# A change to a kernel

A Trainium2 kernel in raw Bass. Each change is traced through the code before it is run; then its result is given, and at the end why.

## The inputs

The reference program's inputs, by name, type and shape:

~~~text
L0_attn_a_hidden_states: float32 [2, 2048, 256]
L0_attn_a_Wq: float32 [256, 256]
L0_attn_a_Wk: float32 [256, 256]
L0_attn_a_Wv: float32 [256, 256]
L0_attn_a_Wc: float32 [256, 256]
L0_attn_a_terrace_mix: float32 [64]
L0_attn_a_index_decays: float32 [16, 64]
L0_attn_a_mega_decays: float32 [16]
L0_attn_b_w_gate: float32 [256, 4]
L0_attn_b_w_q: float32 [256, 128]
L0_attn_b_w_k: float32 [4, 256, 128]
L0_attn_b_w_v: float32 [4, 256, 256]
L0_attn_b_w_gk1: float32 [4, 256, 16]
L0_attn_b_w_gk2: float32 [4, 16, 128]
L0_attn_b_b_gk: float32 [4, 128]
L0_attn_b_w_ks: float32 [256, 128]
L0_attn_b_w_vs: float32 [256, 256]
L0_attn_b_w_gk1s: float32 [256, 16]
L0_attn_b_w_gk2s: float32 [16, 128]
L0_attn_b_b_gks: float32 [128]
L0_attn_b_w_g: float32 [256, 256]
L0_attn_b_w_o: float32 [256, 256]
L0_attn_b_norm_w: float32 [64]
L0_ffn_gate_w: float32 [16, 256]
L0_ffn_w_gate: float32 [16, 256, 128]
L0_ffn_w_up: float32 [16, 256, 128]
L0_ffn_w_down: float32 [16, 128, 256]
L0_ffn_ws_gate: float32 [256, 128]
L0_ffn_ws_up: float32 [256, 128]
L0_ffn_ws_down: float32 [128, 256]
~~~

## The kernel

This version passes the check below. Parts that the changes do not touch are left out, as marked.

~~~python
import numpy as np
import concourse.bass as bass
from concourse import mybir
from contextlib import ExitStack
F32 = mybir.dt.float32
BF16 = mybir.dt.bfloat16
U32 = mybir.dt.uint32
ALU = mybir.AluOpType
ACT = mybir.ActivationFunctionType
AX = mybir.AxisListType
ds = bass.ds
P = 128
B, L, D = 2, 2048, 256
T = B * L
KC = D // P
NT = L // P
LN_EPS = 1e-5
H, DH, SEG = 16, 16, 64
R = L // SEG
HH = H // 2
# ... lines 21 to 23 left out
EV = DH + 1
SCALE = float(DH) ** -0.5
Q_PARTS = ((0, 3), (0, 2), (0, 1))
K_REPS = (3, 2, 1)
SLOTS = 6
class Mem:
    def __init__(self, nc, ctx, tag):
        self.nc, self.ctx, self.tag = nc, ctx, tag
        self.sems = []
        ctx.callback(self.clear)
    def sb(self, name, shape, dt=F32):
        return self.ctx.enter_context(self.nc.sbuf_tensor(self.tag + name, shape, dt))
    def ps(self, name, shape, dt=F32):
        return self.ctx.enter_context(self.nc.psum_tensor(self.tag + name, shape, dt))
    def sem(self, name):
        self.sems.append(self.nc.alloc_semaphore(self.tag + name))
        return self.sems[-1]
    def clear(self):
        self.nc.clear_and_free_semaphores(self.sems)
        self.nc.all_engine_barrier()
# ... lines 44 to 48 left out
def make_identity(pool, ident, made):
    pool.memset(ident[:, :], 0.0).then_inc(made, 1)
    pool.wait_ge(made, 1)
    pool.affine_select(out=ident[:, :], in_=ident[:, :], compare_op=ALU.not_equal, fill=1.0, base=0,
# ... lines 53 to 59 stand in the diff
        W = G * P
        NS = T // W
        NSB = L // W
        ORDER = (2, 3, 0, 1)
        TW = SEG + P
        mask32 = m.sb("mask32", [P, TW])
        wqk_s = m.sb("wqk", [P, 2, KC, D])
# ... lines 67 to 74 stand in the diff
        part = m.sb("part", [P, 2, 4, 3, W], BF16)
        rest = m.sb("rest", [P, 2, 4, W])
        kk, vv = m.sb("kk", [P, B, H, NT * DH]), m.sb("vv", [P, B, H, NT * EV])
        p_T = [m.ps(f"T{k}", [P, W]) for k in range(KC)]
        p_qk = [m.ps(f"qk{j}", [P, W]) for j in range(3)]
        p_v = m.ps("v", [P, 2, D])
        p_k = [m.ps(f"k{j}", [P, 2, D]) for j in range(2)]
        tmix, dec = m.sb("tmix", [P, 1]), m.sb("dec", [P, H])
        lam, lam_raw = m.sb("lam", [R, H]), m.sb("lam_raw", [R, H])
        gap, gap_i = m.sb("gap", [R, R]), m.sb("gap_i", [R, R], mybir.dt.int32)
# ... lines 85 to 97 stand in the diff
        def _(sp):
            for n in range(NS):
                if n:
                    sp.dma_start(x_s[:, n, :, :], x[n * W:(n + 1) * W, :].rearrange("(t p) d -> p t d", p=P)
                                 ).then_inc(x_in[n], 16)
# ... lines 103 to 115 stand in the diff
                    for v in range(2):
                        sp.wait_ge(stored[0][v], NSB // 2 * 6 * 16)
                    sp.wait_ge(tok_out[0], NSB * 16)
                    slot = 0
                    for lo, hi in Q_PARTS:
                        for p in range(lo, hi):
                            sp.dma_start(sq[slot * DH:(slot + 1) * DH, 0, :], q_parts[p, 0:DH, :]).then_inc(head_in, 16)
                            slot += 1
                if n == NSB + 2:
                    slot = 0
                    for p, reps in enumerate(K_REPS):
                        for _ in range(reps):
                            sp.dma_start(sk[slot * DH:(slot + 1) * DH, 0, :], k_parts[p, 0:DH, :]).then_inc(head_in, 16)
                            slot += 1
                    sp.dma_start(kh[:, 0, :], k_tok[0, :, :]).then_inc(head_in, 16)
                    sp.dma_start(vh[:, 0, :], v_tok[0, :, :]).then_inc(head_in, 16)
                    sp.dma_start(vs[0:SEG, 0, EV:NT * EV], v_tok[0, SEG:P, 0:(NT - 1) * EV]).then_inc(head_in, 16)
                    sp.dma_start(vs[SEG:P, 0, :], v_tok[0, 0:SEG, :]).then_inc(head_in, 16)
                for i, j in enumerate(ORDER):
                    dst, half = (q_parts, k_parts)[j // 2], j % 2 * P
                    if j < 2:
                        sp.wait_ge(s_full, 4 * n + i + 1)
                        sp.dma_start(q_full[half:half + P, n * W:(n + 1) * W], full[:, u, j, :]).then_inc(stored[b][u], 16)
                        sp.wait_ge(g_p2, 2 * n + j + 1)
                        sp.wait_ge(s_c1, 4 * n + i + 1)
                    else:
# ... lines 142 to 147 stand in the diff
                    sp.wait_ge(s_kk, 2 * n + 2)
                    sp.dma_start(v_tok[b * H:(b + 1) * H, :, t0 * EV:t1 * EV].rearrange("h p n -> p h n"),
# ... lines 150 to 173 stand in the diff
                               pattern=[[-1, TW]], channel_multiplier=1).then_inc(made, 1)
            pool.wait_ge(made, 5)
            pool.memset(mask32[SEG:P, 0:SEG], MASKED).then_inc(made, 1)
            pool.wait_ge(made, 6)
            pool.tensor_copy(identb[:, :], ident[:, :]).then_inc(made, 1)
            for z in range(2):
                ins = pool.tensor_copy(mask[:, z, :].rearrange("p (s c) -> p s c", s=2),
                                       mask32[:, :].unsqueeze(1).to_broadcast([P, 2, TW]))
            ins.then_inc(made, 1)
            pool.wait_ge(made, 8)
            pool.memset(mask[:, 1, 0:SEG], MASKED).then_inc(made, 1)
            pool.wait_ge(cmade, 2)
            pool.memset(vv[:, :, :, :].rearrange("p b h (t e) -> p (b h) t e", e=EV)[:, :, :, DH:EV], 1.0
                        ).then_inc(ones_set, 1)
            for n in range(NS):
                u = n % 2
# ... lines 190 to 202 stand in the diff
                if n:
                    dve.wait_ge(x_in[n], 16)
                for t in range(G):
                    if n == 0:
                        dve.wait_ge(first_in[t], 16)
                    nc.vector.bn_stats(stats[:, n, t, :], x_s[:, n, t, :]).then_inc(s_stat, 1)
# ... lines 209 to 224 stand in the diff
                    dve.wait_ge(stored[(n - 2) // NSB][u], ((n - 2) % NSB // 2 + 1) * 6 * 16)
                for i, j in ((0, 2), (1, 3)):
                    dve.wait_ge(s_full, 4 * n + i + 1)
                    nc.vector.tensor_copy(part[:, u, j, 0, :], full[:, u, j, :]).then_inc(s_c0, 1)
# ... lines 229 to 241 left out
                                            ).then_inc(s_p2, 1)
                if n + 2 < NS:
                    stats_of(n + 2)
                for i, j in ((2, 0), (3, 1)):
# ... lines 246 to 263 stand in the diff
                    act.wait_ge(s_T, n * KC)
                for t in range(G):
                    ins = nc.scalar.activation(hn[:, t, :], x_s[:, n, t, :], ACT.Identity, bias=nbias[:, n, t:t + 1],
                                               scale=rstd[:, n, t:t + 1])
                ins.then_inc(s_hn, 1)
# ... lines 269 to 274 left out
            def keep_full(n, i):
                j = ORDER[i]
                act.wait_ge(s_qk, 4 * n + i + 1)
                if n >= 2 and i == 0:
                    act.wait_ge(stored[(n - 2) // NSB][n % 2], ((n - 2) % NSB // 2 + 1) * 6 * 16)
                    act.wait_ge(s_kT, 2 * (n - 2) + 2)
                nc.scalar.activation(full[:, n % 2, j, :], p_qk[(4 * n + i) % 3][:, :], ACT.Copy,
                                     scale=-SCALE if j < 2 else 1.0).then_inc(s_full, 1)
            def keep_v(n, i):
                b, t0 = n // NSB, n % NSB * G + 2 * i
# ... lines 285 to 287 left out
                nc.scalar.copy(vv[:, b, :, :].rearrange("p h (t e) -> p t h e", e=EV)[:, t0:t0 + 2, :, 0:DH],
                               p_v[:, :, :].rearrange("p t (h e) -> p t h e", h=H)).then_inc(s_vv, 1)
            def keep_k(n, i):
                b, t0 = n // NSB, n % NSB * G + 2 * i
# ... lines 292 to 301 stand in the diff
                if n + 1 < NS:
                    normalise(n + 1)
                keep_full(n, 2)
                keep_full(n, 3)
# ... lines 306 to 325 stand in the diff
            def turn(n):
                pe.wait_ge(s_hn, n + 1)
                if n:
                    pe.wait_ge(s_hT, n * KC)
                for k in range(KC):
                    for t in range(G):
                        ins = nc.tensor.transpose(p_T[k][:, t * P:(t + 1) * P], hn[:, t, k * P:(k + 1) * P], ident[:, :])
# ... lines 333 to 350 left out
            def turn_keys(n, i):
# ... lines 352 to 354 left out
                for t in range(2):
                    at = (2 * i + t) * P
                    for half in range(2):
                        ins = nc.tensor.transpose(p_k[i][:, t, half * P:(half + 1) * P],
                                                  full[:, n % 2, 2 + half, at:at + P], ident[:, :])
# ... lines 360 to 372 left out
CH = 1024
NQ = 4
KK = 3
# ... lines 376 to 382 stand in the diff
        KVW = DH * DH + 1
        NHEAD = B * H
        NG = NHEAD * NQ
# ... lines 386 to 391 stand in the diff
        def blocks(q):
            every = [(s, j, c0, w) for s, t in enumerate(QUADS[q]) for j, (c0, w) in enumerate(chunks(t))]
            small = [[b for b in every if b[3] == w] for w in sorted({b[3] for b in every if b[3] <= CW})]
# ... lines 395 to 418 left out
        kvr, kvn = m.sb("kvr", [P, KVW]), m.sb("kvn", [R, 2, DH * DH])
        den, rden = m.sb("den", [R, 1]), m.sb("rden", [R, 1])
# ... lines 421 to 432 left out
        s_TT, s_TTs, s_O, s_invt, s_Y = m.sem("TT"), m.sem("TTs"), m.sem("OT"), m.sem("inv_t"), m.sem("Y")
        s_P, s_pc, s_pT, s_pTs = m.sem("pcs_mm"), m.sem("pcs_copy"), m.sem("pcsT_mm"), m.sem("pcsT_copy")
        s_kvo, s_KV, s_kvr, s_K2 = m.sem("kvo"), m.sem("KV"), m.sem("kvr"), m.sem("K2")
        s_own, kvc_in, s_keep = m.sem("own"), m.sem("kvc_in"), m.sem("keep")
# ... lines 437 to 440 left out
        def _(sp):
            def load_qk(n):
                u, slot = n % 2, 0
                for lo, hi in Q_PARTS:
                    for part in range(lo, hi):
                        sp.dma_start(sq[slot * DH:(slot + 1) * DH, u, :],
# ... lines 447 to 449 left out
                for part, reps in enumerate(K_REPS):
                    for _ in range(reps):
                        sp.dma_start(sk[slot * DH:(slot + 1) * DH, u, :],
                                     k_parts[part, n * DH:(n + 1) * DH, :]).then_inc(qk_in[u], 16)
                        slot += 1
            def load_kv(n):
                u = n % 2
                sp.dma_start(kh[:, u, :], k_tok[n, :, :]).then_inc(kv_in[u], 16)
                sp.dma_start(vh[:, u, :], v_tok[n, :, :]).then_inc(kv_in[u], 16)
                sp.dma_start(vs[0:SEG, u, EV:NT * EV], v_tok[n, SEG:P, 0:(NT - 1) * EV]).then_inc(kv_in[u], 16)
                sp.dma_start(vs[SEG:P, u, :], v_tok[n, 0:SEG, :]).then_inc(kv_in[u], 16)
            load_qk(1)
            load_kv(1)
# ... lines 463 to 468 stand in the diff
                    load_kv(n + 2)
                sp.wait_ge(s_kvn, n + 1)
                sp.dma_start(kv_dram[n, :, :, :].rearrange("d r e -> r d e"),
                             kvn[:, n % 2, :].rearrange("r (d e) -> r d e", d=DH)).then_inc(kv_out[n % 2], 16)
                if n == H + 1:
                    for u in range(2):
                        sp.wait_ge(kv_out[u], 16 * (n // 2 + 1))
                    sp.dma_start(kvc[:, :, :, :], kv_dram[0:H, :, :, :].rearrange("(j h) d r e -> (h d) j r e", j=KC)
                                 ).then_inc(kvc_in, 16)
                    sp.dma_start(q0[:, :, :], q_full[:, 0:4 * P].rearrange("(k p) t -> p k t", k=KC)).then_inc(ahead, 16)
                    sp.dma_start(x0[:, :, :], rows(x, 0, 4)).then_inc(ahead, 16)
                    sp.dma_start(wc_s[:, :, :], wc).then_inc(ahead, 16)
# ... lines 481 to 484 left out
        def _(pool):
# ... lines 486 to 489 left out
            pool.memset(vs[0:SEG, :, 0:EV], 0.0).then_inc(s_ready, 1)
            pool.wait_ge(s_ready, 3)
            def differences(g):
                pool.wait_ge(s_top, g + 1)
                pool.tensor_tensor(diff[:, g % 2, :, :], mn[:, g % NQ, :, :],
                                   top[:, g % 2, :].unsqueeze(2).to_broadcast([P, NQ, KK]), ALU.subtract
# ... lines 496 to 563 left out
            pool.memset(own[:, :, :], 1.0).then_inc(s_own, 1)
            pool.wait_ge(s_own, 1)
            pool.affine_select(out=own[:, :, :], in_=own[:, :, :], compare_op=ALU.is_ge, fill=0.0, base=0,
                               pattern=[[-DH, HH], [0, DH]], channel_multiplier=1).then_inc(s_own, 1)
            pool.wait_ge(s_own, 2)
            pool.affine_select(out=own[:, :, :], in_=own[:, :, :], compare_op=ALU.is_ge, fill=0.0, base=DH - 1,
                               pattern=[[DH, HH], [0, DH]], channel_multiplier=-1).then_inc(s_own, 1)
# ... lines 571 to 581 left out
        def _(act):
            act.wait_ge(s_ready, 1)
            def window_exps(g):
# ... lines 585 to 589 left out
                for s in range(NQ):
                    at = s // 2 * CW + s % 2 * TW
                    ins = nc.scalar.activation(Tt[:, q, s, :], S[v % NS_B][:, at:at + TW], ACT.Exp,
                                               bias=mn[:, q, s, 0:1], scale=-1.0)
                ins.then_inc(s_E, 1)
            def exps(g, k):
# ... lines 596 to 598 left out
                for i, (s, j, c0, w) in enumerate(units[q][k - 1]):
                    at = e_at[QUADS[q][s]] + c0
                    ins = nc.scalar.activation(E[:, at:at + w], S[v % NS_B][:, i * CW:i * CW + w], ACT.Exp,
                                               bias=mn[:, q, s, 1 + j:2 + j], scale=-1.0,
                                               accum_out=rs[:, q, s, 1 + j:2 + j])
                ins.then_inc(s_E, 1)
            def factors(g):
                act.wait_ge(s_diff, g + 1)
                nc.scalar.activation(f[:, g % NQ, :, :], diff[:, g % 2, :, :], ACT.Exp, scale=-1.0).then_inc(s_f, 1)
# ... lines 608 to 644 left out
        def _(dve):
            nc.vector.tensor_scalar(keep[:, :], tw[:, :], 1.0 / SCALE, -1.0 / SCALE, ALU.mult, ALU.add).then_inc(s_keep, 1)
# ... lines 647 to 671 left out
            def inverses(g):
                dve.wait_ge(s_tot, g + 1)
                nc.vector.reciprocal(inv[:, g % 2, :], tot[:, g % 2, :]).then_inc(s_inv, 1)
# ... lines 675 to 679 left out
            def outputs(g):
# ... lines 681 to 684 left out
                nc.vector.reciprocal(inv_t[:, g % 2, :], o[:, :, DH]).then_inc(s_invt, 1)
# ... lines 686 to 691 left out
            def normalise(n):
                u = n % 2
                dve.wait_ge(s_K2, n + 1)
                nc.vector.tensor_scalar(den[:, :], M[0:R, DH * DH:KVW], NOISE_EPS, None, ALU.add).then_inc(s_den, 1)
                dve.wait_ge(s_den, 2 * n + 1)
                nc.vector.reciprocal(rden[:, :], den[:, :]).then_inc(s_den, 1)
# ... lines 698 to 700 left out
                nc.vector.tensor_scalar(kvn[:, u, :], M[0:R, 0:DH * DH], rden[:, 0:1], None, ALU.mult).then_inc(s_kvn, 1)
# ... lines 702 to 887 left out
def phase_merge(nc, x, q_full, Y, kvc, q0, x0, wc_s, kv_dram, own, state, keep, hx, K):
    with ExitStack() as ctx:
        m = Mem(nc, ctx, "mg_")
        G = 2
        W = G * P
        NS = T // W
        SS = W // SEG
        LW = 2 * W
        ident = m.sb("ident", [P, P])
# ... lines 897 to 903 left out
        NR = K * 4
        stats, mv = m.sb("stats", [P, NR, 6]), m.sb("mv", [P, NR, 2])
        varied, half, rstd, shift, nbias = (m.sb(k, [P, NR]) for k in ("varied", "half", "rstd", "shift", "nbias"))
        s_stat, s_var, s_rstd, s_hn = (m.sem(k) for k in ("stat", "var", "rstd", "hn"))
        made, kv_in = m.sem("made"), m.sem("kv_in")
        q_in, x_in = ([m.sem(f"{k}{c}") for c in range(NS // 2)] for k in ("q_in", "x_in"))
        s_state, s_lin, s_y, s_T, s_yT, s_zmm, s_z = (m.sem(k) for k in ("state", "lin", "y", "T", "yT", "zmm", "z"))
# ... lines 911 to 927 left out
        def _(pool):
            pool.memset(ident[:, :], 0.0).then_inc(made, 1)
            pool.wait_ge(made, 1)
            pool.affine_select(out=ident[:, :], in_=ident[:, :], compare_op=ALU.not_equal, fill=1.0, base=0,
                               pattern=[[-1, P]], channel_multiplier=1).then_inc(made, 1)
            pool.memset(half[:, :], -0.5).then_inc(made, 1)
            pool.wait_ge(made, 3)
            def scale_of(k):
                a, z = k * 4, (k + 1) * 4
                pool.wait_ge(s_var, z)
                pool.tensor_scalar(varied[:, a:z], mv[:, a:z, 1], LN_EPS, None, ALU.add).then_inc(s_rstd, 1)
                pool.wait_ge(s_rstd, 4 * k + 1)
                pool.tensor_tensor(rstd[:, a:z], varied[:, a:z], half[:, a:z], ALU.pow).then_inc(s_rstd, 1)
                pool.wait_ge(s_rstd, 4 * k + 2)
                pool.tensor_tensor(shift[:, a:z], mv[:, a:z, 0], rstd[:, a:z], ALU.mult).then_inc(s_rstd, 1)
                pool.wait_ge(s_rstd, 4 * k + 3)
                pool.tensor_scalar(nbias[:, a:z], shift[:, a:z], -1.0, None, ALU.mult).then_inc(s_rstd, 1)
# ... lines 945 to 958 left out
        def _(act):
            for n in range(NS):
# ... lines 961 to 964 left out
                if n >= 7 and n % 2 and (n - 7) // 2 < K:
                    k = (n - 7) // 2
                    act.wait_ge(s_rstd, 4 * (k + 1))
                    for a in range(k * 4, (k + 1) * 4):
                        nc.scalar.activation(hx[:, a, 0:D], Y[:, a, :], ACT.Identity, bias=nbias[:, a:a + 1],
                                             scale=rstd[:, a:a + 1]).then_inc(s_hn, 1)
# ... lines 971 to 1048 left out
NE, MH, TOPK = 16, 128, 2
ROUTE_SCALE = 2.5
MIN_SUM = 1e-20
NTT = T // P
# ... lines 1053 to 1057 left out
def phase_moe(nc, acc, tw, gate, w_gu, w_down, xs, yb, memory_rows, x_out, tag, hx, K):
    with ExitStack() as ctx:
        m = Mem(nc, ctx, tag)
        I32 = mybir.dt.int32
        G = 4
        W = G * P
        NS = T // W
# ... lines 1065 to 1071 left out
        ident = m.sb("ident", [P, P])
# ... lines 1073 to 1083 left out
        stats, mv = m.sb("stats", [P, NTT, 6]), m.sb("mv", [P, NTT, 2])
        rstd, shift, nbias = m.sb("rstd", [P, NTT]), m.sb("shift", [P, NTT]), m.sb("nbias", [P, NTT])
        varied, half = m.sb("varied", [P, NTT]), m.sb("half", [P, NTT])
# ... lines 1087 to 1100 left out
        before, step_at = m.sb("before", [P, NE]), m.sb("step_at", [P, NE])
        pe_j, row_j = m.sb("pe_j", [P, 1]), m.sb("row_j", [P, 1])
        spread = m.sb("spread", [P, 2, P])
# ... lines 1104 to 1117 left out
        made, gate_in, shared_in, gu_in, down_in, dummy_out = (
            m.sem(k) for k in ("made", "gate_in", "shared_in", "gu_in", "down_in", "dummy_out"))
        s_stat, s_var, s_rstd, s_hn = (m.sem(k) for k in ("stat", "var", "rstd", "hn"))
# ... lines 1121 to 1131 left out
        s_mix, stored, blanked, cleared = m.sem("mix"), m.sem("stored"), m.sem("blanked"), m.sem("cleared")
# ... lines 1133 to 1202 left out
            def scale_of(k):
                a, z = SETS[k][0] * G, SETS[k][1] * G
                pool.wait_ge(s_var, z - K * G)
                pool.tensor_scalar(varied[:, a:z], mv[:, a:z, 1], LN_EPS, None, ALU.add).then_inc(s_rstd, 1)
                pool.wait_ge(s_rstd, 4 * k + 1)
                pool.tensor_tensor(rstd[:, a:z], varied[:, a:z], half[:, a:z], ALU.pow).then_inc(s_rstd, 1)
                pool.wait_ge(s_rstd, 4 * k + 2)
                pool.tensor_tensor(shift[:, a:z], mv[:, a:z, 0], rstd[:, a:z], ALU.mult).then_inc(s_rstd, 1)
                pool.wait_ge(s_rstd, 4 * k + 3)
                pool.tensor_scalar(nbias[:, a:z], shift[:, a:z], -1.0, None, ALU.mult).then_inc(s_rstd, 1)
# ... lines 1213 to 1550 left out
GH, GK, GV = 4, 32, 64
# ... lines 1552 to 1554 left out
def phase_route(nc, acc, tw_f, yb, w_gate, gx, hT_dram, tw_dram, weights, w_gk1t, w_gk2, w12):
    with ExitStack() as ctx:
        m = Mem(nc, ctx, "rt_")
        I32 = mybir.dt.int32
        G = 4
        W = G * P
        NS = T // W
        NB = 5
        SETS = ((0, 1), (1, 3), (3, 5), (5, NS))
        ident = m.sb("ident", [P, P])
# ... lines 1565 to 1572 left out
        tw = m.sb("tw", [P, NTT, TOPK])
        slot = m.sb("slot", [P, NTT, TOPK], U32)
        stats, mv = m.sb("stats", [P, NTT, 6]), m.sb("mv", [P, NTT, 2])
        varied, rstd, shift, nbias = (m.sb(k, [P, NTT]) for k in ("varied", "rstd", "shift", "nbias"))
# ... lines 1577 to 1589 left out
        made, gate_in, s_mix, kept_out = (m.sem(k) for k in ("made", "gate_in", "mix", "kept_out"))
# ... lines 1591 to 1593 left out
        s_stat, s_var, s_rstd, s_hn = (m.sem(k) for k in ("stat", "var", "rstd", "hn"))
# ... lines 1595 to 1657 left out
            def scale_of(k):
                a, z = SETS[k][0] * G, SETS[k][1] * G
                pool.wait_ge(s_var, z)
                pool.tensor_scalar(varied[:, a:z], mv[:, a:z, 1], LN_EPS, None, ALU.add).then_inc(s_rstd, 1)
                pool.wait_ge(s_rstd, 4 * k + 1)
                pool.tensor_tensor(rstd[:, a:z], varied[:, a:z], half[:, a:z], ALU.pow).then_inc(s_rstd, 1)
                pool.wait_ge(s_rstd, 4 * k + 2)
                pool.tensor_tensor(shift[:, a:z], mv[:, a:z, 0], rstd[:, a:z], ALU.mult).then_inc(s_rstd, 1)
                pool.wait_ge(s_rstd, 4 * k + 3)
                pool.tensor_scalar(nbias[:, a:z], shift[:, a:z], -1.0, None, ALU.mult).then_inc(s_rstd, 1)
# ... lines 1668 to 1860 left out
def phase_gla(nc, gx, hT_dram, wq, wk, wv, w12, bg, yb, o_dram, ident, later, won, wo, nw):
    with ExitStack() as ctx:
        m = Mem(nc, ctx, "gl_")
        U = 4
        UP = U * P
# ... lines 1866 to 1870 left out
        NSTATE = B * NM + B
        BLOCKS = (4, 8, 16, 32, 64)
        BASE, TOP = 0, len(BLOCKS) + 1
# ... lines 1874 to 1889 left out
        X, Y = m.sb("X", [P, 2, TOP + 1, UP]), m.sb("Y", [P, 2, TOP + 1, UP])
        DEC = [UP // (2 * s) for s in BLOCKS]
        DOFF = [sum(DEC[:i]) for i in range(len(DEC) + 1)]
        dec = m.sb("dec", [P, 2, DOFF[-1]])
# ... lines 1894 to 1897 left out
        state = m.sb("state", [P, NSTATE, GV])
# ... lines 1899 to 1907 left out
        made, masked = m.sem("made"), m.sem("masked")
# ... lines 1909 to 1913 left out
        s_zb, s_gate, s_g, s_c, s_r, s_d, s_ex = (m.sem(k) for k in ("zb", "gate", "g", "c", "r", "d", "ex"))
        s_base, s_Xm, s_Xc, s_Ym, s_Yc, s_dec = (m.sem(k) for k in ("base", "Xm", "Xc", "Ym", "Yc", "dec"))
# ... lines 1916 to 2061 left out
        def _(act):
# ... lines 2063 to 2101 left out
            def carry(a, levels):
                z = a % 2
                for i in levels:
# ... lines 2105 to 2112 left out
                    x0 = X[:, z, l, :].rearrange("p (n r) -> p n r", r=2 * s)
# ... lines 2114 to 2183 left out
        def _(dve):
# ... lines 2185 to 2213 left out
            def base(a):
# ... lines 2215 to 2228 left out
            def carry(a, levels):
                z = a % 2
                for i in levels:
# ... lines 2232 to 2244 left out
                    x0 = X[:, z, l, :].rearrange("p (n r) -> p n r", r=2 * s)
# ... lines 2246 to 2250 left out
            def place(p, s):
                l, n = MASKED.index(s), BK // (2 * s)
                mask = masks_b[:, l, :].bitcast(U32).rearrange("p (n r) -> p n r", r=2 * s)[:, :, s:2 * s]
# ... lines 2254 to 2310 left out
        def _(pe):
# ... lines 2312 to 2330 left out
            def gate(a):
                if shared(a):
                    pe.wait_ge(turned[a % 2], (a // (B + 1) // 2 + 1) * 64)
                else:
                    pe.wait_ge(s_hTe, 2 * own(a) + 2)
# ... lines 2336 to 2494 left out
def phase_final(nc, acc, hT_dram, o_dram, yb, ident, wg, won, tw, hT, hx):
    with ExitStack() as ctx:
        m = Mem(nc, ctx, "fn_")
        G = 4
        W = G * P
        NS = T // W
        NB = 3
        half = m.sb("half", [P, G * GH])
        stats, mv = m.sb("stats", [P, G, 6]), m.sb("mv", [P, G, 2])
        varied, rstd, shift, nbias = (m.sb(k, [P, G]) for k in ("varied", "rstd", "shift", "nbias"))
        s_stat, s_var, s_rstd, s_hn = (m.sem(k) for k in ("stat", "var", "rstd", "hn"))
        o = m.sb("o", [P, NB, G, D])
        yin = m.sb("yin", [P, NB, G, TOPK * D])
        sq, silu = m.sb("sq", [P, 2, G * D]), m.sb("silu", [P, 2, G * D])
        ss, var, inv = (m.sb(k, [P, 2, G * GH]) for k in ("ss", "var", "inv"))
# ... lines 2510 to 2512 left out
        made = m.sem("made")
# ... lines 2514 to 2516 left out
        s_g, s_silu, s_mix, s_sq, s_gated, s_inv, s_y = (
            m.sem(k) for k in ("g", "silu", "mix", "sq", "gated", "inv", "y"))
# ... lines 2519 to 2544 left out
        def _(pool):
            pool.memset(half[:, :], -0.5).then_inc(made, 1)
            pool.wait_ge(made, 1)
            for n in range(NS):
                u = n % 2
                pool.wait_ge(s_sq, n + 1)
                pool.tensor_scalar(var[:, u, :], ss[:, u, :], 1.0 / GV, RMS_EPS, ALU.mult, ALU.add).then_inc(s_inv, 1)
# ... lines 2552 to 2554 left out
                pool.tensor_tensor(inv[:, u, :], var[:, u, :], half[:, :], ALU.pow).then_inc(s_inv, 1)
            pool.wait_ge(s_var, G)
            pool.tensor_scalar(varied[:, :], mv[:, :, 1], LN_EPS, None, ALU.add).then_inc(s_rstd, 1)
            pool.wait_ge(s_rstd, 1)
            pool.tensor_tensor(rstd[:, :], varied[:, :], half[:, 0:G], ALU.pow).then_inc(s_rstd, 1)
            pool.wait_ge(s_rstd, 2)
            pool.tensor_tensor(shift[:, :], mv[:, :, 0], rstd[:, :], ALU.mult).then_inc(s_rstd, 1)
            pool.wait_ge(s_rstd, 3)
            pool.tensor_scalar(nbias[:, :], shift[:, :], -1.0, None, ALU.mult).then_inc(s_rstd, 1)
        @block.scalar
        def _(act):
# ... lines 2566 to 2590 left out
            act.wait_ge(s_rstd, 4)
            for a in range(G):
                nc.scalar.activation(hx[:, a, 0:D], acc[:, a, :], ACT.Identity, bias=nbias[:, a:a + 1],
                                     scale=rstd[:, a:a + 1]).then_inc(s_hn, 1)
            act.wait_ge(s_hn, G)
        @block.vector
        def _(dve):
# ... lines 2598 to 2644 left out
            for a in range(G):
                nc.vector.bn_stats(stats[:, a, :], acc[:, a, :]).then_inc(s_stat, 1)
            dve.wait_ge(s_stat, G)
            for a in range(G):
                nc.vector.bn_aggr(mv[:, a, :], stats[:, a, :]).then_inc(s_var, 1)
            residual(NS - 1)
        @block.tensor
        def _(pe):
# ... lines 2653 to 2663 left out
            def turn(n):
# ... lines 2665 to 2667 left out
                for k in range(KC):
                    for t in range(G):
                        ins = nc.tensor.transpose(p_T[:, k, t * P:(t + 1) * P],
                                                  y[:, n % 2, t * D + k * P:t * D + (k + 1) * P], ident[:, :])
# ... lines 2672 to 2690 left out
def build(nc, a, ctx):
    def scratch(name, shape, dt=F32):
        return nc.dram_tensor(name, shape, dt).ap()
    q_parts, k_parts = scratch("q_parts", [3, B * D, L], BF16), scratch("k_parts", [3, B * D, L], BF16)
    q_full = scratch("q_full", [D, T])
    k_tok, v_tok = scratch("k_tok", [B * H, P, NT * DH]), scratch("v_tok", [B * H, P, NT * EV])
    kv_dram = scratch("kv_sums", [B * H, DH, R, DH])
    whole = ctx.enter_context
    Y = whole(nc.sbuf_tensor("stream", [P, B * NT, D], F32))
    tw = whole(nc.sbuf_tensor("stream_tw", [P, NTT, TOPK], F32))
    with ExitStack() as shared:
        gate_w = shared.enter_context(nc.sbuf_tensor("am_gate", [P, 1], F32))
        eid = shared.enter_context(nc.sbuf_tensor("am_eid", [P, H, 2], F32))
        decay = shared.enter_context(nc.sbuf_tensor("am_decay", [P, H, R], F32))
        sq = shared.enter_context(nc.sbuf_tensor("am_sq", [SLOTS * DH, 2, L], BF16))
        sk = shared.enter_context(nc.sbuf_tensor("am_sk", [SLOTS * DH, 2, L], BF16))
        kh = shared.enter_context(nc.sbuf_tensor("am_kh", [P, 2, NT * DH], F32))
        vh = shared.enter_context(nc.sbuf_tensor("am_vh", [P, 2, NT * EV], F32))
        vs = shared.enter_context(nc.sbuf_tensor("am_vs", [P, 2, NT * EV], F32))
# ... lines 2710 to 2717 stand in the diff
        wc_s = shared.enter_context(nc.sbuf_tensor("am_wc", [P, KC, D], F32))
        own = shared.enter_context(nc.sbuf_tensor("am_own", [P, HH, DH], F32))
# ... lines 2720 to 2726 stand in the diff
        hx = shared.enter_context(nc.sbuf_tensor("m1_rows", [P, NTT, XW], F32))
        phase_merge(nc, a["x"], q_full, Y, kvc, q0, x0, wc_s, kv_dram, own, state, keep, hx, 4)
        phase_moe(nc, Y, tw, a["f_gate"], a["f_wgu"], a["f_wd"], xs, yb, gx, None, "m1_", hx, 4)
    with ExitStack() as shared:
        def tile(name, shape):
            return shared.enter_context(nc.sbuf_tensor("ready_" + name, shape, F32))
        ident, wg, won = tile("ident", [P, P]), tile("wg", [P, KC, D]), tile("won", [P, KC, D])
        wo, nw = tile("wo", [P, KC, D]), tile("nw", [P, 1])
        tw_b, hT = tile("tw_b", [P, NTT, TOPK]), tile("hT", [P, 2, KC, 4 * P])
        with ExitStack() as kept:
            def early(name, shape):
                return kept.enter_context(nc.sbuf_tensor("ready_" + name, shape, F32))
# ... lines 2739 to 2742 left out
            phase_route(nc, Y, tw, yb, a["b_gate"], gx, hT_dram, tw_dram, weights, a["b_gk1t"], a["b_gk2"], w12)
# ... lines 2744 to 2747 left out
            phase_gla(nc, gx, hT_dram, wq, wk, wv, w12, bg, yb, o_dram, ident, later, won, wo, nw)
        hx = tile("rows", [P, NTT, XW])
        phase_final(nc, Y, hT_dram, o_dram, yb, ident, wg, won, tw_b, hT, hx)
        phase_moe(nc, Y, tw, a["f_gate"], a["f_wgu"], a["f_wd"], xs, yb, None, a["out"], "m2_", hx, 1)
def kernel(**inputs):
    import concourse.bacc as bacc
    from concourse.bass_utils import run_bass_kernel_spmd
    def chunks(w):
        return np.ascontiguousarray(w.reshape(KC, P, -1).transpose(1, 0, 2))
    def stacked(w, shared):
        return np.concatenate([w, shared[None]]).reshape(len(w) + 1, KC, P, -1).transpose(2, 0, 1, 3)
    def part(prefix):
        return {k[len(prefix):]: np.asarray(v) for k, v in inputs.items() if k.startswith(prefix)}
    a, b, f = part("L0_attn_a_"), part("L0_attn_b_"), part("L0_ffn_")
    arrays = {
# ... lines 2763 to 2779 left out
        "b_norm": np.tile(b["norm_w"], P // GV).reshape(P, 1),
# ... lines 2781 to 2796 left out
~~~

## The check

Each version is built for the chip and then run in the instruction-level simulator with its race detector on. The run must end, and the outputs must be finite and agree with the reference within bounds. A version can fail by a data race, a semaphore race, a deadlock, NaN or inf, wrong values, a read of memory that it has not written, or a refusal by the build. The simulator fills memory that was never written with NaN and refuses most reads of bytes that still belong to an earlier tile.

## Change 1, to the kernel above

~~~diff
--- before.py
+++ after.py
@@ -53,7 +53,7 @@
                        pattern=[[-1, P]], channel_multiplier=1).then_inc(made, 1)
 def phase_project(nc, x, wq, wk, wv, q_parts, k_parts, q_full, k_tok, v_tok, terrace_mix, index_decays, mega_decays,
                   tw, eid, decay, stream, sq, sk, kh, vh, vs,
-                  ident, identb, mask):
+                  ident, identb, mask, stored, tok_out):
     with ExitStack() as ctx:
         m = Mem(nc, ctx, "pj_")
         G = 4
@@ -67,8 +67,9 @@
         wv_s = m.sb("wv", [P, KC, D])
         x_s = stream[:, :, :].rearrange("p (n t) d -> p n t d", t=G)
         stats, mv = m.sb("stats", [P, NS, G, 6]), m.sb("mv", [P, NS, G, 2])
-        std, rstd, nbias = m.sb("std", [P, NS, G]), m.sb("rstd", [P, NS, G]), m.sb("nbias", [P, NS, G])
-        eps = m.sb("eps", [P, 1])
+        varied, rstd, nbias = m.sb("varied", [P, NS, G]), m.sb("rstd", [P, NS, G]), m.sb("nbias", [P, NS, G])
+        power = m.sb("power", [P, G])
+        tw_e, tw_1 = m.sb("tw_e", [P, 1]), m.sb("tw_1", [P, 1])
         hn = m.sb("hn", [P, G, D])
         hT = m.sb("hT", [P, 2, KC, W])
         full = m.sb("full", [P, 2, 4, W])
@@ -85,13 +86,12 @@
         cin, cmade, s_lam, cdone, cut, spread = (m.sem(k) for k in ("const_in", "const_made", "lam", "const_done", "cut", "spread"))
         w_in, made, ones_set = m.sem("w_in"), m.sem("made"), m.sem("ones_set")
         x_in = [m.sem(f"x_in{n}") for n in range(NS)]
-        s_stat, s_var, s_std, s_rstd, s_nb, s_hn = (m.sem(k) for k in ("stat", "var", "std", "rstd", "nbias", "hn"))
+        s_stat, s_var, s_varied, s_rstd, s_nb, s_hn = (m.sem(k) for k in ("stat", "var", "varied", "rstd", "nbias", "hn"))
+        s_gate, s_T1 = m.sem("gate_exp"), m.sem("gate_sum")
         s_T, s_hT, s_qk, s_full = (m.sem(k) for k in ("T", "hT", "qk", "full"))
         s_v, s_vv, s_kT, s_kk = (m.sem(k) for k in ("v", "vv", "kT", "kk"))
         s_c0, s_r, s_c1, s_p2 = (m.sem(k) for k in ("cast0", "rest", "cast1", "part2"))
         g_r, g_p2 = m.sem("pool_rest"), m.sem("pool_part2")
-        stored = [[m.sem(f"stored{b}{u}") for u in range(2)] for b in range(B)]
-        tok_out = [m.sem(f"tok_out{b}") for b in range(B)]
         head_in, first_in = m.sem("head_in"), [m.sem(f"first_in{t}") for t in range(G)]
         block = ctx.enter_context(nc.Block())
         @block.sync
@@ -103,13 +103,13 @@
                 else:
                     for t in range(G):
                         sp.dma_start(x_s[:, 0, t, :], x[t * P:(t + 1) * P, :]).then_inc(first_in[t], 16)
+                    for u in range(2):
+                        sp.dma_start(tmix[u * SEG:(u + 1) * SEG, :], terrace_mix).then_inc(cin, 16)
+                        sp.dma_start(dec[u * SEG:(u + 1) * SEG, :], index_decays).then_inc(cin, 16)
+                    sp.dma_start(lam_raw[:, :], mega_decays.to_broadcast([R, H])).then_inc(cin, 16)
                     sp.dma_start(wqk_s[:, 1, :, :], wk).then_inc(w_in, 16)
                     sp.dma_start(wqk_s[:, 0, :, :], wq).then_inc(w_in, 16)
                     sp.dma_start(wv_s[:, :, :], wv).then_inc(w_in, 16)
-            for u in range(2):
-                sp.dma_start(tmix[u * SEG:(u + 1) * SEG, :], terrace_mix).then_inc(cin, 16)
-                sp.dma_start(dec[u * SEG:(u + 1) * SEG, :], index_decays).then_inc(cin, 16)
-            sp.dma_start(lam_raw[:, :], mega_decays.to_broadcast([R, H])).then_inc(cin, 16)
             for n in range(NS):
                 b, st, u = n // NSB, n % NSB, n % 2
                 if n == NSB + 1:
@@ -142,6 +142,10 @@
                         sp.wait_ge(s_p2, 2 * n + j - 1)
                     sp.dma_start(dst[:, b * D + half:b * D + half + P, st * W:(st + 1) * W].rearrange("s p t -> p s t"),
                                  part[:, u, j, :, :]).then_inc(stored[b][u], 16)
+                if n == 2:
+                    sp.wait_ge(cut, 1)
+                    for j in range(1, P // R):
+                        sp.dma_start(decay[j * R:(j + 1) * R, :, :], decay[0:R, :, :]).then_inc(spread, 16)
                 if st % 2:
                     t0, t1 = (st - 1) * G, (st + 1) * G
                     sp.wait_ge(s_vv, 2 * n + 2)
@@ -150,24 +154,24 @@
                                  vv[:, b, :, t0 * EV:t1 * EV]).then_inc(tok_out[b], 16)
                     sp.dma_start(k_tok[b * H:(b + 1) * H, :, t0 * DH:t1 * DH].rearrange("h p n -> p h n"),
                                  kk[:, b, :, t0 * DH:t1 * DH]).then_inc(tok_out[b], 16)
-            sp.wait_ge(cut, 1)
-            for j in range(1, P // R):
-                sp.dma_start(decay[j * R:(j + 1) * R, :, :], decay[0:R, :, :]).then_inc(spread, 16)
             sp.wait_ge(spread, 16 * (P // R - 1))
             sp.wait_ge(head_in, 16 * (2 * SLOTS + 4))
-            for b in range(B):
-                sp.wait_ge(tok_out[b], NSB * 16)
-                for u in range(2):
-                    sp.wait_ge(stored[b][u], NSB // 2 * 6 * 16)
         @block.gpsimd
         def _(pool):
-            pool.memset(eps[:, :], LN_EPS).then_inc(made, 1)
+            pool.memset(power[:, :], -0.5).then_inc(made, 1)
             pool.memset(ident[:, :], 0.0).then_inc(made, 1)
             pool.wait_ge(made, 2)
             pool.affine_select(out=ident[:, :], in_=ident[:, :], compare_op=ALU.not_equal, fill=1.0, base=0,
                                pattern=[[-1, P]], channel_multiplier=1).then_inc(made, 1)
             pool.memset(eid[:, :, :], 0.0).then_inc(cmade, 1)
             pool.iota(gap_i[:, :], pattern=[[1, R]], base=-1, channel_multiplier=-1).then_inc(cmade, 1)
+            def scale_of(n):
+                pool.wait_ge(s_var, (n + 1) * G)
+                pool.tensor_scalar(varied[:, n, :], mv[:, n, :, 1], LN_EPS, None, ALU.add).then_inc(s_varied, 1)
+                pool.wait_ge(s_varied, n + 1)
+                pool.tensor_tensor(rstd[:, n, :], varied[:, n, :], power[:, :], ALU.pow).then_inc(s_rstd, 1)
+            scale_of(0)
+            scale_of(1)
             pool.memset(mask32[:, :], 0.0).then_inc(made, 1)
             pool.wait_ge(made, 4)
             pool.affine_select(out=mask32[:, :], in_=mask32[:, :], compare_op=ALU.is_ge, fill=MASKED, base=SEG,
@@ -190,13 +194,16 @@
                 for j in range(2):
                     pool.wait_ge(s_c0, 4 * n + j + 3)
                     pool.tensor_tensor(rest[:, u, j, :], full[:, u, j, :], part[:, u, j, 0, :], ALU.subtract).then_inc(g_r, 1)
+                if n + 2 < NS:
+                    scale_of(n + 2)
                 for j in range(2):
                     pool.wait_ge(s_c1, 4 * n + j + 3)
                     pool.tensor_tensor(part[:, u, j, 2, :], rest[:, u, j, :], part[:, u, j, 1, :], ALU.subtract).then_inc(g_p2, 1)
+                if n == 0:
+                    pool.wait_ge(cdone, 2 + H)
+                    pool.affine_select(out=decay[0:R, :, :], in_=decay[0:R, :, :], compare_op=ALU.is_gt, fill=0.0, base=0,
+                                       pattern=[[0, H], [1, R]], channel_multiplier=-1).then_inc(cut, 1)
             pool.wait_ge(g_p2, 2 * NS)
-            pool.wait_ge(cdone, 3 + H)
-            pool.affine_select(out=decay[0:R, :, :], in_=decay[0:R, :, :], compare_op=ALU.is_gt, fill=0.0, base=0,
-                               pattern=[[0, H], [1, R]], channel_multiplier=-1).then_inc(cut, 1)
         @block.vector
         def _(dve):
             def stats_of(n):
@@ -209,16 +216,23 @@
                 dve.wait_ge(s_stat, (n + 1) * G)
                 for t in range(G):
                     nc.vector.bn_aggr(mv[:, n, t, :], stats[:, n, t, :]).then_inc(s_var, 1)
-            def scale_of(n):
-                dve.wait_ge(s_std, n + 1)
-                nc.vector.reciprocal(rstd[:, n, :], std[:, n, :]).then_inc(s_rstd, 1)
+            def shift_of(n):
                 dve.wait_ge(s_rstd, n + 1)
                 nc.vector.scalar_tensor_tensor(nbias[:, n, :], mv[:, n, :, 0], -1.0, rstd[:, n, :], ALU.mult,
                                                ALU.mult).then_inc(s_nb, 1)
             stats_of(0)
-            scale_of(0)
+            shift_of(0)
             stats_of(1)
-            scale_of(1)
+            shift_of(1)
+            dve.wait_ge(cin, 80)
+            dve.wait_ge(cmade, 2)
+            nc.vector.tensor_scalar(lam[:, :], lam_raw[:, :], float(SEG), float(np.log(2.0)), ALU.mult,
+                                    ALU.min).then_inc(s_lam, 1)
+            nc.vector.tensor_scalar(gap[:, :], gap_i[:, :], 0.0, None, ALU.max).then_inc(s_lam, 1)
+            dve.wait_ge(s_gate, 1)
+            nc.vector.tensor_scalar(tw_1[:, :], tw_e[:, :], 1.0, None, ALU.add).then_inc(s_T1, 1)
+            dve.wait_ge(s_T1, 1)
+            nc.vector.reciprocal(tw[:, :], tw_1[:, :])
             for n in range(NS):
                 u = n % 2
                 if n >= 2:
@@ -246,18 +260,9 @@
                     dve.wait_ge(g_r, 2 * n + j + 1)
                     nc.vector.tensor_copy(part[:, u, j, 1, :], rest[:, u, j, :]).then_inc(s_c1, 1)
                 if n + 2 < NS:
-                    scale_of(n + 2)
-            dve.wait_ge(cin, 80)
-            dve.wait_ge(cmade, 2)
-            nc.vector.tensor_scalar(lam[:, :], lam_raw[:, :], float(SEG), float(np.log(2.0)), ALU.mult,
-                                    ALU.min).then_inc(s_lam, 1)
-            nc.vector.tensor_scalar(gap[:, :], gap_i[:, :], 0.0, None, ALU.max).then_inc(s_lam, 1)
+                    shift_of(n + 2)
         @block.scalar
         def _(act):
-            act.wait_ge(made, 1)
-            def deviation(n):
-                act.wait_ge(s_var, (n + 1) * G)
-                nc.scalar.activation(std[:, n, :], mv[:, n, :, 1], ACT.Sqrt, bias=eps[:, 0:1]).then_inc(s_std, 1)
             def normalise(n):
                 act.wait_ge(s_nb, n + 1)
                 if n:
@@ -292,10 +297,17 @@
                 act.wait_ge(s_kT, 2 * n + i + 1)
                 nc.scalar.copy(kk[:, b, :, :].rearrange("p h (t e) -> p t h e", e=DH)[:, t0:t0 + 2, :, :],
                                p_k[i][:, :, :].rearrange("p t (h e) -> p t h e", h=H)).then_inc(s_kk, 1)
-            deviation(0)
+            act.wait_ge(cin, 80)
+            act.wait_ge(cmade, 2)
+            nc.scalar.activation(tw_e[:, :], tmix[:, :], ACT.Exp, scale=-1.0).then_inc(s_gate, 1)
+            for u in range(2):
+                nc.scalar.activation(eid[u * SEG:(u + 1) * SEG, :, u], dec[u * SEG:(u + 1) * SEG, :],
+                                     ACT.Exp).then_inc(cdone, 1)
             normalise(0)
-            deviation(1)
             keep_turned(0)
+            act.wait_ge(s_lam, 2)
+            for h in range(H):
+                nc.scalar.activation(decay[0:R, h, :], gap[:, :], ACT.Exp, scale=lam[:, h:h + 1]).then_inc(cdone, 1)
             for n in range(NS):
                 keep_full(n, 0)
                 keep_full(n, 1)
@@ -306,20 +318,9 @@
                 keep_v(n, 0)
                 if n + 1 < NS:
                     keep_turned(n + 1)
-                if n + 2 < NS:
-                    deviation(n + 2)
                 keep_v(n, 1)
                 keep_k(n, 0)
                 keep_k(n, 1)
-            act.wait_ge(cin, 80)
-            act.wait_ge(cmade, 2)
-            nc.scalar.activation(tw[:, :], tmix[:, :], ACT.Sigmoid).then_inc(cdone, 1)
-            for u in range(2):
-                nc.scalar.activation(eid[u * SEG:(u + 1) * SEG, :, u], dec[u * SEG:(u + 1) * SEG, :],
-                                     ACT.Exp).then_inc(cdone, 1)
-            act.wait_ge(s_lam, 2)
-            for h in range(H):
-                nc.scalar.activation(decay[0:R, h, :], gap[:, :], ACT.Exp, scale=lam[:, h:h + 1]).then_inc(cdone, 1)
         @block.tensor
         def _(pe):
             pe.wait_ge(made, 3)
@@ -376,7 +377,7 @@
 QUADS = [(i, 7 - i, 8 + i, NT - 1 - i) for i in range(NQ)]
 MISSING = 3.0e38
 def phase_attend(nc, q_parts, k_parts, k_tok, v_tok, tw, eid, decay, sq, sk, kh, vh, vs, ident, identb, mask, Y, kv_dram, x, q_full, wc, kvc,
-                 q0, x0, wc_s, own, state, keep):
+                 q0, x0, wc_s, own, state, keep, stored, tok_out):
     with ExitStack() as ctx:
         m = Mem(nc, ctx, "at_")
         TW = SEG + P
@@ -386,6 +387,7 @@
         PAD = R - 2
         NB = CH // P
         NS_B = 3
+        STEPS = L // (4 * P)
         STRIPS = [slice(x, x + R) for x in range(0, P, R)]
         def chunks(t):
             return [(c, min(CH, t * P - c)) for c in range(0, t * P, CH)]
@@ -463,6 +465,10 @@
             for n in range(NHEAD):
                 if n + 2 < NHEAD:
                     sp.wait_ge(s_S, (n + 1) * UH)
+                    if n + 2 == H:
+                        for u in range(2):
+                            sp.wait_ge(stored[1][u], STEPS // 2 * 6 * 16)
+                        sp.wait_ge(tok_out[1], STEPS * 16)
                     load_qk(n + 2)
                     sp.wait_ge(s_O, (n + 1) * NQ)
                     sp.wait_ge(s_kvo, n + 1)
@@ -2710,8 +2716,12 @@
         ident = shared.enter_context(nc.sbuf_tensor("am_ident", [P, P], F32))
         identb = shared.enter_context(nc.sbuf_tensor("am_identb", [P, P], BF16))
         mask = shared.enter_context(nc.sbuf_tensor("am_mask", [P, 2, 2 * (SEG + P)], BF16))
+        across = Mem(nc, shared, "pa_")
+        stored = [[across.sem(f"stored{b}{u}") for u in range(2)] for b in range(B)]
+        tok_out = [across.sem(f"tok_out{b}") for b in range(B)]
         phase_project(nc, a["x"], a["a_wq"], a["a_wk"], a["a_wv"], q_parts, k_parts, q_full, k_tok, v_tok, a["a_mix"],
-                      a["a_index_decays"], a["a_mega_decays"], gate_w, eid, decay, Y, sq, sk, kh, vh, vs, ident, identb, mask)
+                      a["a_index_decays"], a["a_mega_decays"], gate_w, eid, decay, Y, sq, sk, kh, vh, vs, ident, identb, mask,
+                      stored, tok_out)
         kvc = shared.enter_context(nc.sbuf_tensor("am_kvc", [P, KC, R, DH], F32))
         q0 = shared.enter_context(nc.sbuf_tensor("am_q0", [P, KC, 4 * P], F32))
         x0 = shared.enter_context(nc.sbuf_tensor("am_x0", [P, 4, D], F32))
@@ -2720,7 +2730,7 @@
         state = shared.enter_context(nc.sbuf_tensor("am_state", [P, 2, KC, 2 * P // SEG, HH, DH], F32))
         keep = shared.enter_context(nc.sbuf_tensor("am_keep", [P, 1], F32))
         phase_attend(nc, q_parts, k_parts, k_tok, v_tok, gate_w, eid, decay, sq, sk, kh, vh, vs, ident, identb, mask, Y,
-                     kv_dram, a["x"], q_full, a["a_wc"], kvc, q0, x0, wc_s, own, state, keep)
+                     kv_dram, a["x"], q_full, a["a_wc"], kvc, q0, x0, wc_s, own, state, keep, stored, tok_out)
         xs, yb = scratch("expert_rows", [HOME + P, XW]), scratch("expert_out", [T, TOPK * D])
         gx, hT_dram = scratch("memory_rows", [B * NM * CAP, XW]), scratch("hT", [KC, P, T])
         tw_dram, o_dram = scratch("memory_weights", [P, NTT * TOPK]), scratch("o_shared", [T, D])
~~~

### Trace

1. The hunks, in order.
 - `phase_project` takes `stored` and `tok_out` as arguments.
 - `std` and `eps` go; `varied`, `power` [P, 4], `tw_e` and `tw_1` come. `s_std` becomes `s_varied`; `s_gate` and `s_T1` are new. The six `stored`/`tok_out` semaphores leave "pj_".
 - SP issues the five constant loads before the weights. The decay spread moves to `n == 2`. The closing waits on `tok_out` and `stored` go.
 - Pool sets `power` to -0.5 and gains `scale_of` (add, then pow). Its `affine_select` on `decay` moves into `n == 0`, with `cdone` target `2 + H`.
 - DVE gets `shift_of`; the `lam`, `gap` and gate arithmetic come before the loop.
 - ACT loses `deviation`; the Exp constants come before the loop.
 - `phase_attend` waits for `stored[1]` and `tok_out[1]` before `load_qk(H)`, with `STEPS = 4`.
 - `build` makes the six semaphores in `across`, on `shared`.

2. Constants. `cin` gets 2*2+1 = 5 loads, 80, which is what ACT and DVE await. `cmade` reaches 2 from Pool's memset and iota, issued before `scale_of(0)`. ACT then raises `s_gate` to 1 and `cdone` to 2. DVE raises `s_lam` to 2 without waiting for ACT and only then waits for `s_gate`. No cycle. `tw_1` is ordered by `s_T1`. The gate is 1/(1+exp(-x)), which is the sigmoid.

3. Is `tw` safe, its reciprocal having no increment? It has no reader in the projection. In attend, `keep` reads it on DVE after the phase boundary, and DVE performs many waited instructions in between. Strict FIFO is stated for DVE, so its waits on increments of its own later instructions cover the reciprocal too; no missing producer is found.

4. Normalisation. `power` and `ident` raise `made` to 2 and Pool waits for 2 before `power` is read. `scale_of(0)` waits for `s_var >= 4`, writes `varied[:, 0, :]`, waits for `s_varied >= 1`, and writes `rstd`. The shapes are [P, 4] throughout, all in SBUF, and the same pow form stands in `phase_merge` on Pool. DVE `shift_of(0)` waits for `s_rstd >= 1`. For `n + 2 = 7` the thresholds are 32, 8, 8 and 8, matching the total increments.

5. Can Pool and DVE block each other? At n = 0 Pool issues both `g_r` subtractions and then `scale_of(2)`. DVE calls `stats_of(2)` before the loop `for i, j in ((2, 0), (3, 1))`, whose casts await `g_r`. The Pool `g_r` subtractions need only `s_c0`, and the statistics need only `x_in`. After `scale_of(2)` Pool waits for `s_c1`, which DVE raises before `shift_of(2)`. Middle trip n = 3 has the same shape with tile 5, and n = 6, 7 skip `scale_of`. No cycle in the printed lines; lines 229 to 241 are left out.

6. Decay. Pool's first loop trip ends with `cdone >= 18`: 2 `eid` Exps plus 16 decay Exps. ACT issues all 16 before its loop, after `s_lam >= 2` and `normalise(0)`, and neither needs Pool beyond `scale_of(0)`. The cut raises `cut` to 1. SP awaits it at n = 2, then copies rows 0:32 to three strips, `spread` = 48, still awaited at the end with `16 * (P // R - 1)` = 48. Readers in attend come later. This closes.

7. The moved DRAM waits. Per batch and parity, two trips of six stores at 16 give 192, equal to `STEPS // 2 * 6 * 16`. `tok_out[1]` gets two stores at n = 5 and two at n = 7, 64 = `STEPS * 16`. In attend `n + 2 == H` at n = 14, before `load_qk(16)` and `load_kv(16)`, the first reads of batch 1. Heads 1 to 15 read batch 0, covered by the waits at n = 5 of the projection. `q_full` is first read at n = 17. So every DRAM read is ordered.

8. The other side of those stores: who protects their SBUF sources? The stores read `full[:, u, j, :]`, `part[:, u, j, :, :]`, `vv` and `kk`, all "pj_" tensors released when `phase_project` returns. Inside the phase the reuse waits are `stored[(n - 2) // NSB][u]`. At n = 7 that is `stored[1][1] >= 96`, covering trip 5; at n = 6 it is `stored[1][0] >= 96`, covering trip 4. The twelve stores of trips 6 and 7 are awaited nowhere in the projection, nor is `tok_out[1]`, which covers the last four `kk`/`vv` stores.

9. Could a remaining wait cover them? `head_in` counts 2*6+4 = 16 loads. Those were issued at n = 5 and at the start of n = 6, before the last stores. `spread` was issued at n = 2. The Trainium skill's page "DMA: Bandwidth & Descriptors" states that completion is not FIFO per issuing engine and that only the full semaphore count shows a DMA done. So a later transfer on SP that runs on fewer engines would not cover them. `Mem.clear` has an `all_engine_barrier`; it names engines, and no printed line makes it wait for DMA semaphores. Moreover, that page says DMA waits happen on the issuing sequencer, so an idle SP does not mean finished transfers.

10. Do those bytes get new owners? Per-partition placement in the projection, in allocation order: `mask32` 768, `wqk` 4096, `wv` 2048, statistics and small ones about 1.4 KiB, `hn` 4096, `hT` 8192, so `full` begins near 20 KiB. `full` takes 16384, `part` 24576, `rest` 16384, `kk` 32768, `vv` 34816, together about 122 KiB. After release, `kvc` 4096, `q0` 4096, `x0` 4096, `wc_s` 2048, `own` 512, `state` 8192 and `keep` take about 22.5 KiB of the same space, then come the "at_" tensors. Their large declarations (`E`, `Tt`) are left out, yet `E` is indexed by `e_at[QUADS[q][s]] + c0` over widths up to 16*128 = 2048 elements, a quad summing to (t's of 34 or so)*128, more than 4000 elements. Reuse by address from the released base therefore reaches `full` and very probably `part` and beyond.

11. Is a new write ordered after the old reads? ACT's `exps` for head 0 wait on score matmuls and `mn`; head 0's operands came through `head_in`. Nothing on that path waits for `stored[1]` or `tok_out[1]`; SP's wait comes only at n = 14. The first writes of head 0 into the reused bytes are thus unordered with the DMA reads of trips 6 and 7. The removed final waits had covered both the DRAM results and this SBUF reuse; the new ones cover only the former.

12. Semaphore lifetime: the six survive both phases and are cleared when `shared` exits, long after SP's waits in attend. No in-flight increment meets a clear. Six more live semaphores in attend cannot be totalled from printed lines.

13. Weighing. Values, counts and the reordered constants hold. The fault is the reuse of released SBUF under unfinished batch 1 stores. It rests on the barrier not draining DMAs and on exact placement partly left out. The forecast is a data race between a late projection store and an attend-phase write.

Verdict before the run: it fails with a data race (chance of passing: 22 in 100).

### Result

The version read memory that it had not written, or went out of bounds.

~~~text
RuntimeError: Attempt to read data for sbuf tensor pj_kk (id: 35) accessed memory that's potentially conflicting with
  - at_E (line 35, 
~~~

## Trying a fix

Steps 8 to 11 found it: `pj_kk` (id 35) is the source of a `k_tok` store still pending when `at_E` reuses its bytes. The message is cut after "line 35,". SP must await batch 1 before the release; one closing wait group covers every source.

~~~diff
--- before.py
+++ after.py
@@ -157,4 +157,7 @@
             sp.wait_ge(spread, 16 * (P // R - 1))
             sp.wait_ge(head_in, 16 * (2 * SLOTS + 4))
+            sp.wait_ge(tok_out[1], NSB * 16)
+            for u in range(2):
+                sp.wait_ge(stored[1][u], NSB // 2 * 6 * 16)
         @block.gpsimd
         def _(pool):
~~~

`tok_out[1]` must reach 64 and both `stored[1]` semaphores 192, their full totals, so all batch 1 reads of `full`, `part`, `kk` and `vv` end before the release. Batch 0 is awaited at n = 5. The stores are issued before these waits and need nothing after them, so no cycle arises. The attend waits then pass at once. No space or semaphore is added. A fault hidden by the early stop, perhaps in left-out lines, is the remaining risk. Chance of passing: 90 in 100.

The patched version passed the check.

The run confirms that waiting at the end of the projection removes the refusal, and no second fault showed under this check; the patched version was not run on a chip. It is a cure: all batch 1 sources are read before their release. It gives up the overlap of batch 1's last stores with `phase_attend`. The change's waits under `if n + 2 == H:` are now redundant and could go.

## Why change 1 failed

The deciding rule is the simulator's ownership test: it refused a late read of `pj_kk`, whose bytes conflict with the later tensor `at_E`. Before the change, the closing waits on `tok_out[b]` and `stored[b][u]` held the projection open until its stores had read their sources.

A chip is exposed too: nothing orders ACT's writes to `E` for head 0 against the store, since SP's waits come only in its trip `n = 14`. Whether they would meet in time was not run.

The trace in hindsight. Steps 8 to 11 reached the cause; step 13 chose the wrong kind of failure. It forecast "a data race between a late projection store and an attend-phase write". It did not weigh which test would speak first. The check also states a refusal that depends on who owns the bytes. The printed part of the message names a read and a conflicting tensor but no write, which fits that test.

Step 6 said that neither `s_lam >= 2` nor `normalise(0)` needs Pool beyond `scale_of(0)`. That is false for `s_lam`: DVE raises it only after `shift_of(1)`, which waits for `s_rstd >= 2` from Pool's `scale_of(1)`. Pool issues `scale_of(1)` before its loop, so the conclusion that no cycle arises stands, and the patched version, which keeps this order, ran to the end.

Step 10 miscounted. Each quad `(i, 7 - i, 8 + i, NT - 1 - i)` sums to 30, not "34 or so". That gives 3840 elements, not "more than 4000", and the largest t is 15, so 1920 elements rather than 2048. The other sums hold: 124928 bytes from `full` to `vv`, and 23040 bytes for `kvc` to `state`.

Step 10 leaned on `full` and `part`, though its own figures put `kk` about 76 KiB past the start, within the same released region.

To carry over. When a wait on a store's semaphore moves past the end of the scope that owns the store's SBUF source, check the source's release as well as the readers of the DRAM result. Under this check, where another tensor has taken the bytes, expect the late DMA read to be refused.
